# A change to a kernel

A Trainium2 kernel in Tile. Each change is traced through the code before it is run; then its result is given, and at the end why.

## The inputs

From the reference program:

~~~python
kernel_name = 'mk_macaron_d1_jaxref_r8_b4f904'
~~~

The reference program's inputs, by name, type and shape:

~~~text
L0_attn_u: float32 [8, 512, 128]
L0_attn_WA: float32 [128, 128]
L0_attn_WB: float32 [128, 128]
L0_attn_WAf: float32 [128, 128]
L0_attn_WBf: float32 [128, 128]
L0_attn_w1: float32 [1, 128]
L0_attn_w2: float32 [1, 128]
L0_attn_b: float32 [1]
L0_attn_Wc: float32 [1, 128]
L0_ffn_centroids: float32 [64, 128]
L0_ffn_expert_biases: float32 [64]
L0_ffn_Ws_up: float32 [128, 64]
L0_ffn_Ws_down: float32 [64, 128]
L0_ffn_W_up: float32 [64, 128, 64]
L0_ffn_W_down: float32 [64, 64, 128]
~~~

## The kernel

This version passes the check below.

~~~python
from collections import deque
from contextlib import ExitStack
import concourse.bass as bass
import concourse.tile as tile
from concourse import mybir
from concourse.bass_types import dram_disjoint_views
from concourse.masks import make_identity
from concourse._compat import with_exitstack
F32 = mybir.dt.float32
I32 = mybir.dt.int32
AF = mybir.ActivationFunctionType
ALU = mybir.AluOpType
AX = mybir.AxisListType
P = 128
EPS_LN = 1e-5
EPS_W = 1e-8
LOWEST = -3.4028234663852886e38
GROUP = 2
SCALE_LAG = 15
DOWN_LAG = 17
SCALE_END = 5
SHRINK = 40
CW_BUFS = 5
FIRST = 12
PREP_FAST = 50
HID_BUFS = DOWN_LAG + 2
CHUNKS = [(0, (5, 6, 7)), (1, (0, 1, 2))]
DENSE = [(0, s) for s in range(5)] + [(1, s) for s in range(3, 8)]
LATER_X = (2, 3, 4)
QUAD = 4
UNIT_LAG = 4
UNIT_PERIODS = (2, 1, 1)
POOL_RATE = 1.3
UNIT_RATE = 0.3
BACK_BUFS = 9
ADD_LAG = 4
@with_exitstack
def macaron_kernel(
    ctx: ExitStack,
    tc: tile.TileContext,
    x: bass.AP,
    wb: bass.AP,
    wbf: bass.AP,
    w1: bass.AP,
    w2: bass.AP,
    b: bass.AP,
    centroids: bass.AP,
    expert_biases: bass.AP,
    ws_up: bass.AP,
    ws_down: bass.AP,
    w_up: bass.AP,
    w_down: bass.AP,
    out: bass.AP,
):
    nc = tc.nc
    B, T, D = x.shape
    E, _, F = w_up.shape
    NT = T // P
    NP = E // 2
    NG = NP // GROUP
    D1 = D + 1
    K = 8
    H = T // 2
    NH = NT // 2
    assert D == P and 2 * F == P and E == F and NT == 4 and NP % GROUP == 0
    const = ctx.enter_context(tc.tile_pool(name="const", bufs=1))
    resid = ctx.enter_context(tc.tile_pool(name="resid", bufs=1))
    norm = ctx.enter_context(tc.tile_pool(name="norm", bufs=2))
    route = ctx.enter_context(tc.tile_pool(name="route", bufs=2))
    small = ctx.enter_context(tc.tile_pool(name="small", bufs=4))
    cwp = ctx.enter_context(tc.tile_pool(name="cwp", bufs=CW_BUFS))
    hid = ctx.enter_context(tc.tile_pool(name="hid", bufs=HID_BUFS))
    unit = ctx.enter_context(tc.tile_pool(name="unit", bufs=3))
    chunk = ctx.enter_context(tc.tile_pool(name="chunk", bufs=1))
    back = ctx.enter_context(tc.tile_pool(name="back", bufs=BACK_BUFS))
    dram = ctx.enter_context(tc.tile_pool(name="dram", bufs=2, space=bass.MemoryType.DRAM))
    ps_up = ctx.enter_context(tc.tile_pool(name="ps_up", bufs=3, space=bass.MemoryType.PSUM))
    ps_y = ctx.enter_context(tc.tile_pool(name="ps_y", bufs=1, space=bass.MemoryType.PSUM))
    ps_m = ctx.enter_context(tc.tile_pool(name="ps_m", bufs=1, space=bass.MemoryType.PSUM))
    ps_un = ctx.enter_context(tc.tile_pool(name="ps_un", bufs=3, space=bass.MemoryType.PSUM))
    ctx.enter_context(tc.manual_schedule())
    both = ps_m.tile([P, 2, H], F32, name="middle")
    middle = {"a": both[:, 0, :], "b": both[:, 1, :]}
    xs = [
        resid.tile([P, NT, D], F32, tag=f"x{s}", name=f"x{s}") for s in range(B)
    ]
    ident = const.tile([P, P], F32, name="ident")
    make_identity(nc, ident)
    minus_half = const.tile([P, NT], F32, name="minus_half")
    nc.gpsimd.memset(minus_half, -0.5)
    warm = const.tile([P, 1], F32, name="warm")
    nc.scalar.activation(warm, ident[:, 0:1], AF.Silu)
    def load_x(s, a=0, e=NT, by=nc.sync):
        src = x[s].rearrange("(n p) d -> p n d", p=P)
        by.dma_start(out=xs[s][:, a:e, :], in_=src[:, a:e, :])
    wup = const.tile([P, E, F], F32, name="wup")
    wdn = const.tile([P, E, D], F32, name="wdn")
    wsl = const.tile([P, 2, 2, F], F32, name="wsl")
    wsdn = const.tile([P, D], F32, name="wsdn")
    cent = const.tile([E, D], F32, name="cent")
    bias_bc = const.tile([P, E], F32, name="bias_bc")
    wb_sb = const.tile([D, D], F32, name="wb_sb")
    wbf_sb = const.tile([D, D], F32, name="wbf_sb")
    w12 = const.tile([P, 2, D], F32, name="w12")
    w12c = const.tile([D, 2], F32, name="w12c")
    b_bc = const.tile([P, 1], F32, name="b_bc")
    def load_up(e0, e1):
        nc.sync.dma_start(
            out=wup[:, e0:e1, :], in_=w_up[e0:e1].rearrange("e d f -> d e f")
        )
    def load_down(e0, e1, odd, by=nc.sync):
        dst = wdn.rearrange("f (q two) d -> two f q d", two=2)[odd]
        src = w_down[e0:e1].rearrange("(q two) f d -> two f q d", two=2)
        for k in range(2):
            by.dma_start(
                out=dst[k * F : (k + 1) * F, e0 // 2 : e1 // 2, :], in_=src[k ^ odd]
            )
    load_x(0, 0, NH)
    load_x(0, NH, NT)
    nc.sync.dma_start(out=cent, in_=centroids)
    for k in range(2):
        nc.sync.dma_start(out=wsl[:, k, k, :], in_=ws_up)
    load_up(0, E // 8)
    nc.sync.dma_start(out=bias_bc, in_=expert_biases.partition_broadcast(P))
    load_up(E // 8, E // 4)
    load_up(E // 4, E // 2)
    load_x(5)
    load_x(6)
    load_up(E // 2, 3 * E // 4)
    load_x(1)
    load_x(7)
    load_up(3 * E // 4, E)
    for k in range(2):
        nc.sync.dma_start(out=wsdn[k * F : (k + 1) * F, :], in_=ws_down)
    load_down(0, E // 2, 0)
    def load_rest():
        by = nc.scalar
        load_down(E // 2, E, 0, by)
        yield
        yield
        yield
        load_x(LATER_X[0], by=by)
        yield
        yield
        by.dma_start(out=wb_sb, in_=wb)
        by.dma_start(out=wbf_sb, in_=wbf)
        yield
        by.dma_start(out=w12[:, 0, :], in_=w1[0].partition_broadcast(P))
        by.dma_start(out=w12[:, 1, :], in_=w2[0].partition_broadcast(P))
        yield
        with nc.allow_non_contiguous_dma(reason="two columns, once"):
            by.dma_start(out=w12c[:, 0:1], in_=w1.rearrange("o d -> d o"))
            by.dma_start(out=w12c[:, 1:2], in_=w2.rearrange("o d -> d o"))
        by.dma_start(out=b_bc, in_=b.partition_broadcast(P))
        yield
        for s in LATER_X[1:]:
            load_x(s, by=by)
            yield
            yield
        for e in range(0, E, E // 4):
            load_down(e, e + E // 4, 1, by)
            yield
            yield
            yield
    def transposed(dst, src, rows):
        ps = ps_un.tile([P, 512], F32, tag="un", name="turn_ps")
        nc.tensor.transpose(ps[:, :rows], src, ident[:rows, :rows])
        nc.scalar.copy(dst, ps[:, :rows])
    turn_ps = ps_un.tile([P, 512], F32, tag="un", name="cent_ps")
    nc.tensor.transpose(turn_ps[:, :E], cent, ident[:E, :E])
    for k in range(2):
        nc.scalar.copy(wsl[:, k, 1 - k, :], turn_ps[:, :E])
    mix_b = const.tile([P, D1], F32, name="mix_b")
    mix_bf = const.tile([P, D1], F32, name="mix_bf")
    half_b = const.tile([P, 1], F32, name="half_b")
    def make_mix():
        for k, (dst, src) in enumerate(((mix_b, wb_sb), (mix_bf, wbf_sb))):
            transposed(dst[:, :D], src, D)
            ps = ps_un.tile([P, 512], F32, tag="un", name="gate_ps")
            nc.tensor.matmul(
                ps[:, 0:1], lhsT=src, rhs=w12c[:, k : k + 1], start=True, stop=True
            )
            nc.scalar.copy(dst[:, D:D1], ps[:, 0:1])
            yield
        nc.scalar.mul(half_b, b_bc, 0.5)
    G4 = max(len(seqs) for _, seqs in CHUNKS) * NT
    UNITS = G4 * K
    ones = const.tile([P, P], F32, name="ones")
    nc.gpsimd.memset(ones, 1.0)
    below = const.tile([P, P], F32, name="below")
    nc.gpsimd.memset(below, 0.0)
    nc.gpsimd.affine_select(
        out=below,
        in_=below,
        compare_op=ALU.is_ge,
        fill=1.0,
        base=0,
        pattern=[[-1, P]],
        channel_multiplier=1,
    )
    upto = const.tile([E, E], F32, name="upto")
    nc.gpsimd.tensor_tensor(upto, below[:E, :E], ident[:E, :E], ALU.add)
    count = const.tile([E, UNITS], F32, name="count")
    nc.gpsimd.iota(
        count,
        pattern=[[1, UNITS]],
        base=0,
        channel_multiplier=0,
        allow_small_or_imprecise_dtypes=True,
    )
    first_row = const.tile([E, UNITS], F32, name="first_row")
    nc.gpsimd.tensor_scalar(first_row, count, float(P), None, ALU.mult)
    own = const.tile([P, E], F32, name="own")
    nc.gpsimd.iota(
        own,
        pattern=[[P, E]],
        base=1,
        channel_multiplier=0,
        allow_small_or_imprecise_dtypes=True,
    )
    def stats(src, name, parts=1):
        st = small.tile([P, NT, nc.vector.BN_STATS_DIM], F32, tag="st", name=f"st_{name}")
        mv = small.tile([P, NT, nc.vector.BN_AGGR_DIM], F32, tag="mv", name=f"mv_{name}")
        rstd = small.tile([P, NT], F32, tag="rstd", name=f"rstd_{name}")
        for part in range(parts):
            js = range(part * NT // parts, (part + 1) * NT // parts)
            for j in js:
                nc.vector.bn_stats(st[:, j, :], src[:, j, :])
            for j in js:
                nc.vector.bn_aggr(mv[:, j, :], st[:, j, :])
            at = slice(js[0], js[-1] + 1)
            nc.gpsimd.tensor_scalar(rstd[:, at], mv[:, at, 1], EPS_LN, None, ALU.add)
            nc.gpsimd.tensor_tensor(rstd[:, at], rstd[:, at], minus_half[:, at], ALU.pow)
        return mv, rstd
    def normed(src, mv, rstd, name, keep):
        if keep is None:
            u = norm.tile([P, NT, D1], F32, tag="u", name=f"u_{name}")
        else:
            u = chunk.tile([P, NT, D1], F32, tag=f"su{keep}", name=f"u_{name}", bufs=1 if keep == "m" else 2)
        for j in range(NT):
            nc.vector.tensor_scalar(
                u[:, j, :D],
                src[:, j, :],
                mv[:, j, 0:1],
                rstd[:, j : j + 1],
                ALU.subtract,
                ALU.mult,
            )
        return u
    def turned(dst, src, name, parts=1):
        for part in range(parts):
            js = range(part * NT // parts, (part + 1) * NT // parts)
            ps = ps_un.tile([P, len(js) * P], F32, tag="un", name=f"ps_{name}_{part}")
            for n, j in enumerate(js):
                nc.tensor.transpose(ps[:, n * P : (n + 1) * P], src[:, j, :D], ident)
            dst(js[0] * P, (js[-1] + 1) * P, ps)
    def mix(s, stream, keep):
        xt = xs[s]
        mv, rstd = stats(xt, f"mix{s}")
        yield
        u = normed(xt, mv, rstd, f"mix{s}", None if keep is None else "m")
        for k, j in ((0, 0), (1, NT - 1)):
            ew = norm.tile([P, D], F32, tag="ew", name=f"ew{s}_{k}", bufs=1)
            nc.vector.tensor_tensor(ew, u[:, j, :D], w12[:, k, :], ALU.mult)
            nc.vector.tensor_reduce(u[:, j, D:D1], ew, AX.X, ALU.add)
        yield
        yield
        ut = norm.tile([P, T + 1], F32, tag=f"mix{stream}", name=f"mixt{s}", bufs=1)
        nc.gpsimd.memset(ut[:, 0:1], 0.0)
        nc.gpsimd.memset(ut[:, T : T + 1], 0.0)
        turned(lambda a, e, ps: nc.scalar.copy(ut[:, 1:T], ps[:, 1:T]), u, f"mixt{s}")
        yield
        yield
        for j in range(NT):
            pfb = middle[stream][:, :D1]
            nc.tensor.matmul(
                pfb, lhsT=ut[:, j * P : (j + 1) * P], rhs=mix_b, start=True, stop=False
            )
            nc.tensor.matmul(
                pfb, lhsT=ut[:, j * P + 1 : (j + 1) * P + 1], rhs=mix_bf, start=False, stop=True
            )
            if j in (0, NT - 1):
                at = 0 if j == 0 else P - 1
                nc.vector.scalar_tensor_tensor(
                    pfb, u[:, j, :], ident[:, at : at + 1], pfb, ALU.mult, ALU.add
                )
            gam = small.tile([P, 1], F32, tag="gam", name=f"gam{s}_{j}")
            nc.scalar.activation(gam, pfb[:, D:D1], AF.Tanh, bias=half_b, scale=0.5)
            yield
            sg = small.tile([P, 1], F32, tag="sg", name=f"sg{s}_{j}")
            nc.vector.tensor_scalar(sg, gam, 0.5, 0.5, ALU.mult, ALU.add)
            rest = small.tile([P, 1], F32, tag="rest", name=f"rest{s}_{j}")
            nc.vector.tensor_scalar(rest, gam, -0.5, 0.5, ALU.mult, ALU.add)
            nc.vector.scalar_tensor_tensor(
                xt[:, j, :], pfb[:, :D], sg, xt[:, j, :], ALU.mult, ALU.add
            )
            nc.vector.scalar_tensor_tensor(
                xt[:, j, :], u[:, j, :D], rest, xt[:, j, :], ALU.mult, ALU.add
            )
        yield
    items = DENSE
    uts = {}
    cw_ts = {}
    cw_tiles = {}
    finished = set()
    def load_cw(g):
        i, q = divmod(g, NG)
        t = cwp.tile([P, GROUP, T], F32, tag="cw", name=f"cw{g}")
        rows = cw_ts[i][:, GROUP * q : GROUP * (q + 1), :]
        for e in range(2):
            nc.sync.dma_start(
                out=t[e * F : (e + 1) * F, :, :].rearrange("p g t -> p (g t)"),
                in_=rows[e].rearrange("g t -> (g t)").partition_broadcast(F),
            )
        cw_tiles[g] = t
    cw_loaded = 0
    def load_cws(end):
        nonlocal cw_loaded
        while cw_loaded < min(end, len(items) * NG) and cw_loaded // NG in cw_ts:
            load_cw(cw_loaded)
            cw_loaded += 1
    class Item:
        pass
    def front(it, layer, s, name, parts=1, keep=None):
        if layer == 1:
            yield from mix(s, "a" if keep is None else "b", keep)
        mv, rstd = stats(xs[s], f"f{name}", parts)
        yield
        u = normed(xs[s], mv, rstd, f"f{name}", keep)
        it.u = u
        yield
        yield
        tag, bufs = ("ut", 2) if keep is None else ("mixb", 1)
        utt = norm.tile([P, T + 1], F32, tag=tag, name=f"ut{name}", bufs=bufs)
        ut = utt[:, :T]
        turned(lambda a, e, ps: nc.scalar.copy(ut[:, a:e], ps), u, f"ft{name}", parts)
        it.ut = ut
        yield
        sl = ps_un.tile([P, 2, H], F32, tag="un", name=f"sl{name}")
        tag, bufs = ("hsh", 2) if keep is None else ("hshb", 1)
        hsh = small.tile([P, H], F32, tag=tag, name=f"hsh{name}", bufs=bufs)
        lg = route.tile([P, H], F32, tag="lg", name=f"lg{name}")
        for k in range(2):
            nc.tensor.matmul(
                sl[:, k, :],
                lhsT=wsl[:, k, :, :].rearrange("d a f -> d (a f)"),
                rhs=ut[:, k * H : (k + 1) * H],
                start=True,
                stop=True,
            )
        for k in range(2):
            at, other = slice(k * F, (k + 1) * F), slice((1 - k) * F, (2 - k) * F)
            nc.vector.tensor_copy(lg[other, :], sl[other, k, :])
            nc.scalar.activation(hsh[at, :], sl[at, k, :], AF.Silu)
        it.hsh = hsh
        it.lg = lg
        yield
    def routing(it, name, half, stream, chosen=None):
        pa = middle[stream].rearrange("p (j e) -> p j e", j=NT)
        for j in range(NH):
            nc.tensor.transpose(
                pa[:, 2 * j : 2 * j + 2, :].rearrange("p c e -> p (c e)"),
                it.lg[:, j * P : (j + 1) * P],
                ident,
            )
        yield
        biased = route.tile([P, NT, E], F32, tag="biased", name=f"biased{name}")
        nc.vector.tensor_tensor(
            biased, pa, bias_bc.unsqueeze(1).to_broadcast([P, NT, E]), ALU.add
        )
        sig = route.tile([P, NT, E], F32, tag="rsig", name=f"rsig{name}")
        nc.scalar.activation(sig, pa, AF.Sigmoid)
        top = route.tile([P, NT, 8], F32, tag="top", name=f"top{name}")
        left = route.tile([P, NT, E], F32, tag="left", name=f"left{name}")
        for j in range(NT):
            nc.vector.max(top[:, j, :], biased[:, j, :])
        yield
        for j in range(NT):
            nc.vector.match_replace(left[:, j, :], top[:, j, :], biased[:, j, :], LOWEST)
        yield
        if chosen is None:
            chosen = left
        if it.cw is None:
            it.cw = route.tile([P, NT, E], F32, tag="cw", name=f"cwtok{name}")
        cw = it.cw
        nc.vector.tensor_tensor(chosen, left, biased, ALU.not_equal)
        nc.vector.tensor_tensor(cw, sig, chosen, ALU.mult)
        yield
        tot = small.tile([P, NT], F32, tag="tot", name=f"tot{name}")
        nc.vector.tensor_reduce(tot, cw, AX.X, ALU.add)
        nc.vector.tensor_scalar(tot, tot, EPS_W, None, ALU.add)
        inv = small.tile([P, NT], F32, tag="inv", name=f"inv{name}")
        nc.vector.reciprocal(inv, tot)
        if half != 1.0:
            nc.vector.tensor_scalar(inv, inv, half, None, ALU.mult)
        nc.vector.tensor_tensor(
            cw, cw, inv.unsqueeze(2).to_broadcast([P, NT, E]), ALU.mult
        )
        yield
    def shared_now(it, s, name):
        for k in range(2):
            rows = slice(k * F, (k + 1) * F)
            ps = ps_un.tile([P, NH, D], F32, tag="un", name=f"sh{name}_{k}")
            for j in range(NH):
                nc.tensor.matmul(
                    ps[:, j, :],
                    lhsT=it.hsh[rows, j * P : (j + 1) * P],
                    rhs=wsdn[rows, :],
                    start=True,
                    stop=True,
                )
            at = slice(k * NH, (k + 1) * NH)
            nc.vector.scalar_tensor_tensor(
                xs[s][:, at, :], ps, 0.5, xs[s][:, at, :], ALU.mult, ALU.add
            )
    def prep(i):
        layer, s = items[i]
        while layer == 1 and (0, s) not in finished:
            yield True
        it = Item()
        it.cw = None
        for _ in front(it, layer, s, i, 2 if i == 0 else 1):
            yield
        uts[i] = it.ut
        yield from routing(it, i, 1.0, "a")
        yield
        pc = ps_un.tile([P, H], F32, tag="un", name=f"pc{i}")
        for j in range(NH):
            nc.tensor.transpose(
                pc[:, j * P : (j + 1) * P],
                it.cw[:, 2 * j : 2 * j + 2, :].rearrange("p c e -> p (c e)"),
                ident,
            )
        cw_sb = route.tile([P, H], F32, tag="cw_sb", name=f"cw_sb{i}", bufs=1)
        nc.scalar.copy(cw_sb, pc)
        cw_t = dram.tile([2, NP, T], F32, tag="cw_t", name=f"cw_t{i}")
        for k in range(2):
            nc.sync.dma_start(
                out=cw_t[:, :, (1 - k) * H : (2 - k) * H].rearrange("two q t -> q two t"),
                in_=cw_sb[k * E : (k + 1) * E, :],
            )
        cw_ts[i] = cw_t
        yield
        shared_now(it, s, i)
    def done(layer, s, at=slice(0, NT)):
        finished.add((layer, s))
        if layer == 1:
            dst = out[s].rearrange("(n p) d -> p n d", p=P)
            nc.sync.dma_start(out=dst[:, at, :], in_=xs[s][:, at, :])
    def finish(i, yt):
        layer, s = items[i]
        parts = 2 if i == len(items) - 1 else 1
        for part in range(parts):
            js = range(part * NT // parts, (part + 1) * NT // parts)
            po = ps_un.tile([P, len(js), D], F32, tag="un", name=f"po{i}_{part}")
            for n, j in enumerate(js):
                nc.tensor.transpose(po[:, n, :], yt[:, j * P : (j + 1) * P], ident)
            at = slice(js[0], js[-1] + 1)
            nc.vector.tensor_tensor(xs[s][:, at, :], po, xs[s][:, at, :], ALU.add)
            done(layer, s, at)
    class Chunk:
        pass
    scatters = deque()
    gathers = deque()
    coming_units = deque()
    def token_tile(r):
        j, c = divmod(r, 2)
        return j + (2 if c == 0 else 0)
    def at_rows(column):
        rows = small.tile([P, 1], I32, tag="rows", name="rows", bufs=8)
        nc.vector.tensor_copy(rows, column)
        return bass.IndirectOffsetOnAxis(ap=rows, axis=0)
    def sorted_chunk(n):
        layer, seqs = CHUNKS[n]
        ch = Chunk()
        g4 = len(seqs) * NT
        ch.units = E + g4 * K
        more = g4 * K
        ch.rows = g4 * P * K
        ch.seqs, ch.layer, ch.n = seqs, layer, n
        xsort = nc.dram_tensor(f"xsort{n}", (ch.rows + P, D), F32, kind="Internal").ap()
        ch.xsort = xsort
        zeros = hid.tile([P, D], F32, tag="h", name=f"zeros{n}")
        nc.vector.tensor_scalar(zeros, ones, 0.0, None, ALU.mult)
        nc.sync.dma_start(out=xsort[ch.rows :, :], in_=zeros)
        ch.ysort = nc.dram_tensor(f"ysort{n}", (ch.units * P, D), F32, kind="Internal").ap()
        chosen = chunk.tile([P, G4, E], F32, tag="chosen", name=f"chosen{n}")
        weight = chunk.tile([P, G4, E], F32, tag="weight", name=f"weight{n}")
        sofar = chunk.tile([P, G4 + 1, E], F32, tag="sofar", name=f"sofar{n}")
        us = []
        nc.vector.tensor_scalar(sofar[:, 0, :], ones[:, :E], 0.0, None, ALU.mult)
        for q, s in enumerate(seqs):
            while layer == 1 and (0, s) not in finished:
                yield
            it = Item()
            it.cw = weight[:, q * NT : (q + 1) * NT, :]
            name = f"s{n}_{q}"
            for _ in front(it, layer, s, name, keep=q):
                yield
            us.append(it.u)
            shared_now(it, s, name)
            yield
            yield from routing(it, name, 0.5, "b", chosen[:, q * NT : (q + 1) * NT, :])
            for r in range(q * NT, (q + 1) * NT):
                nc.vector.tensor_tensor(
                    sofar[:, r + 1, :], sofar[:, r, :], chosen[:, r, :], ALU.add
                )
            yield
        cps = ps_un.tile([P, 512], F32, tag="un", name=f"cps{n}")
        nc.tensor.matmul(cps[:E, :P], lhsT=sofar[:, g4, :], rhs=ones, start=True, stop=True)
        crep = chunk.tile([E, P], F32, tag="crep", name=f"crep{n}")
        nc.scalar.copy(crep, cps[:E, :P])
        yield
        over = chunk.tile([E, G4], F32, tag="over", name=f"over{n}")
        nc.vector.tensor_scalar(
            over[:, 1:g4], first_row[:, 1:g4], crep[:, 0:1], None, ALU.is_lt
        )
        num = chunk.tile([E, 1], F32, tag="num", name=f"num{n}")
        nc.vector.tensor_reduce(num, over[:, 1:g4], AX.X, ALU.add)
        nrep = chunk.tile([E, P], F32, tag="nrep", name=f"nrep{n}")
        nc.vector.tensor_scalar(nrep, ones[:E, :], num, float(P), ALU.mult, ALU.mult)
        short = chunk.tile([E, 1], F32, tag="short", name=f"short{n}")
        nc.vector.tensor_tensor(short, crep[:, 0:1], nrep[:, 0:1], ALU.subtract)
        yield
        eps = ps_un.tile([P, 512], F32, tag="un", name=f"eps{n}")
        nc.tensor.matmul(eps[:E, 0:1], lhsT=upto, rhs=num, start=True, stop=True)
        nc.tensor.matmul(eps[:, E : 2 * E], lhsT=nrep, rhs=below[:E, :E], start=True, stop=True)
        end = chunk.tile([E, 1], F32, tag="end", name=f"end{n}")
        nc.vector.tensor_copy(end, eps[:E, 0:1])
        further = chunk.tile([P, E], F32, tag="further", name=f"further{n}")
        nc.vector.scalar_tensor_tensor(
            further, eps[:, E : 2 * E], float((E - 1) * P + 1), own, ALU.add, ALU.subtract
        )
        behind = chunk.tile([E, UNITS], F32, tag="behind", name=f"behind{n}")
        nc.vector.tensor_scalar(behind[:, :more], count[:, :more], end, None, ALU.is_ge)
        yield
        ups = ps_un.tile([P, 512], F32, tag="un", name=f"ups{n}")
        for at, lhsT, rhs in (
            (slice(0, E), crep[:, 0:1], below[:E, :E]),
            (slice(E, E + more), short, behind[:, :more]),
            (slice(E + UNITS, E + UNITS + more), ones[:E, 0:1], behind[:, :more]),
        ):
            nc.tensor.matmul(ups[0:1, at], lhsT=lhsT, rhs=rhs, start=True, stop=True)
        rowf = chunk.tile([1, UNITS], F32, tag="rowf", name=f"rowf{n}")
        nc.vector.scalar_tensor_tensor(
            rowf[:, :more],
            ups[0:1, E : E + more],
            float(P),
            first_row[0:1, :more],
            ALU.add,
            ALU.add,
        )
        ch.row = chunk.tile([1, E + UNITS], I32, tag="row", name=f"row{n}", bufs=2)
        nc.vector.tensor_copy(ch.row[:, :E], ups[0:1, :E])
        nc.vector.tensor_scalar(
            ch.row[:, E : E + more], rowf[:, :more], float(ch.rows), None, ALU.min
        )
        quads = more // QUAD
        ch.expert = chunk.tile([1, UNITS // QUAD, QUAD + 2], I32, tag="expert", name=f"expert{n}", bufs=2)
        nc.vector.tensor_scalar(
            ch.expert[:, :quads, :QUAD],
            ups[0:1, E + UNITS : E + UNITS + more].rearrange("o (q k) -> o q k", k=QUAD),
            float(E - 1),
            None,
            ALU.min,
        )
        nc.vector.tensor_scalar(
            ch.expert[:, :quads, QUAD:], ch.expert[:, :quads, 1:QUAD:2], 1, None, ALU.bitwise_xor
        )
        yield
        ch.place = []
        kept = []
        def ranks(pos, at, alone):
            nc.tensor.matmul(pos, lhsT=below, rhs=chosen[:, at, :], start=True, stop=False)
            nc.tensor.matmul(pos, lhsT=ones, rhs=sofar[:, at, :], start=False, stop=alone)
        views = dram_disjoint_views(xsort, g4 * K)
        strict = below[:E, :E].unsqueeze(1).to_broadcast([E, NT, E])
        for q, s in enumerate(seqs):
            at = slice(q * NT, (q + 1) * NT)
            pos = middle["b"].rearrange("p (j e) -> p j e", j=NT)
            ranks(pos, at, False)
            nc.tensor.matmul(pos, lhsT=crep, rhs=strict, start=False, stop=True)
            yield
            row_key = chunk.tile([P, NT, E], F32, tag="row_key", name=f"row_key{n}_{q}")
            nc.vector.scalar_tensor_tensor(
                row_key, pos, 1.0, chosen[:, at, :], ALU.add, ALU.mult
            )
            yield
            ranks(pos, at, True)
            yield
            key = chunk.tile([P, NT, E], F32, tag=f"key{q}", name=f"key{n}_{q}")
            nc.vector.scalar_tensor_tensor(
                key,
                pos,
                float(P),
                further.unsqueeze(1).to_broadcast([P, NT, E]),
                ALU.is_ge,
                ALU.mult,
            )
            nc.vector.tensor_tensor(key, key, pos, ALU.add)
            yield
            nc.vector.tensor_tensor(
                key, key, own.unsqueeze(1).to_broadcast([P, NT, E]), ALU.add
            )
            nc.vector.tensor_tensor(key, key, chosen[:, at, :], ALU.mult)
            yield
            best = chunk.tile([P, 2, NT, K], F32, tag=f"best{q}", name=f"best{n}_{q}")
            for k, t in enumerate((row_key, key)):
                for r in range(NT):
                    nc.vector.max(best[:, k, r, :], t[:, r, :])
                yield
            place = chunk.tile([P, 2, NT, K], I32, tag=f"place{q}", name=f"place{n}_{q}", bufs=2)
            nc.vector.tensor_scalar(place, best, -1.0, None, ALU.add)
            share = chunk.tile([P, NT, K], F32, tag=f"share{q}", name=f"share{n}_{q}", bufs=2)
            kept.append((key, best, share))
            ch.place.append((place, share))
            for r in range(NT):
                for k in range(K):
                    scatters.append(
                        lambda u=us[q], place=place, r=r, k=k, to=views[
                            (q * NT + r) * K + k
                        ]: scatter(u, place, r, k, to)
                    )
            yield
        scatters.append(lambda: coming_units.append(ch))
        for q, (key, best, share) in enumerate(kept):
            for r in range(NT):
                for k in range(K):
                    junk = small.tile([P, E], F32, tag="junk", name="junk", bufs=2)
                    nc.vector.scalar_tensor_tensor(
                        junk,
                        key[:, r, :],
                        best[:, 1, r, k : k + 1],
                        weight[:, q * NT + r, :],
                        ALU.is_equal,
                        ALU.mult,
                        accum_out=share[:, r, k : k + 1],
                    )
                    if k % 4 == 3:
                        yield
    def scatter(u, place, r, k, to):
        nc.gpsimd.indirect_dma_start(
            out=to,
            out_offset=at_rows(place[:, 0, r, k : k + 1]),
            in_=u[:, token_tile(r), :D],
            in_offset=None,
        )
    def load_unit(ch, g):
        un = Item()
        un.ch, un.g = ch, g
        un.first = g < E // QUAD
        at = slice(QUAD * g, QUAD * (g + 1))
        _, rows = nc.values_load_multi_w_load_instructions(
            ch.row[0:1, at],
            engines=[mybir.EngineType.SP],
            min_val=0,
            max_val=ch.rows,
            skip_runtime_bounds_check_because="the rows are at most the last one here",
        )
        un.x = hid.tile([P, QUAD, D], F32, tag="h", name=f"ux{ch.n}_{g}")
        for k in range(QUAD):
            nc.sync.dma_start(out=un.x[:, k, :], in_=ch.xsort[bass.ds(rows[k], P), :])
        return un
    def take(un, ks):
        if un.first:
            return
        if ks[0] == 0:
            _, un.experts = nc.values_load_multi_w_load_instructions(
                un.ch.expert[0:1, un.g - E // QUAD, :],
                engines=[mybir.EngineType.Activation],
                min_val=0,
                max_val=E - 1,
                skip_runtime_bounds_check_because="the experts are at most the last one here",
            )
            un.wu = unit.tile([P, QUAD, F], F32, tag="uwu", name=f"uwu{un.ch.n}_{un.g}")
            un.wd = unit.tile([P, QUAD // 2, D], F32, tag="uwd", name=f"uwd{un.ch.n}_{un.g}")
        for k in ks:
            q, half = divmod(k, 2)
            at = slice(half * F, (half + 1) * F)
            e = bass.ds(un.experts[k], 1)
            nc.scalar.copy(un.wu[:, k, :], wup[:, e, :].rearrange("p a f -> p (a f)"))
            e = bass.ds(un.experts[QUAD + q if half else k], 1)
            nc.scalar.copy(un.wd[at, q, :], wdn[at, e, :].rearrange("p a f -> p (a f)"))
    def turn_unit(un):
        ps = ps_un.tile([P, QUAD, P], F32, tag="un", name="unx")
        for k in range(QUAD):
            nc.tensor.transpose(ps[:, k, :], un.x[:, k, :], ident)
        un.xt = hid.tile([P, QUAD, P], F32, tag="h", name=f"uxt{un.ch.n}_{un.g}")
        nc.scalar.copy(un.xt, ps)
    def up_unit(un):
        ps = ps_un.tile([P, QUAD // 2, P], F32, tag="un", name="unh")
        for k in range(QUAD):
            q, half = divmod(k, 2)
            nc.tensor.matmul(
                ps[half * F : (half + 1) * F, q, :],
                lhsT=wup[:, QUAD * un.g + k, :] if un.first else un.wu[:, k, :],
                rhs=un.xt[:, k, :],
                start=True,
                stop=True,
            )
        un.h = unit.tile([P, QUAD // 2, P], F32, tag="uh", name=f"uh{un.ch.n}_{un.g}")
        nc.scalar.activation(un.h, ps, AF.Silu)
    def down_unit(un):
        two = [ps_un.tile([P, QUAD // 2, D], F32, tag="un", name="uny") for _ in range(2)]
        for k in range(QUAD):
            q, half = divmod(k, 2)
            rows = slice(half * F, (half + 1) * F)
            nc.tensor.matmul(
                two[half][:, q, :],
                lhsT=un.h[rows, q, :],
                rhs=wdn[rows, QUAD * un.g + 2 * q, :] if un.first else un.wd[rows, q, :],
                start=True,
                stop=True,
            )
        un.y = hid.tile([P, QUAD // 2, 2, D], F32, tag="h", name=f"uy{un.ch.n}_{un.g}")
        nc.scalar.copy(un.y[:, :, 0, :], two[0])
        nc.vector.tensor_copy(un.y[:, :, 1, :], two[1])
    def store_unit(un):
        dst = un.ch.ysort.rearrange("(u p) d -> p u d", p=P)
        nc.sync.dma_start(
            out=dst[:, QUAD * un.g : QUAD * (un.g + 1), :],
            in_=un.y.rearrange("p q a d -> p (q a) d"),
        )
        un.ch.stored += 1
        if un.ch.stored == un.ch.units // QUAD:
            combine(un.ch)
    sums = deque()
    def combine(ch):
        for q, s in enumerate(ch.seqs):
            place, share = ch.place[q]
            for r in range(NT):
                for k in range(K):
                    gathers.append(
                        lambda s=s, r=r, k=k, place=place, share=share: gather(
                            ch, s, r, k, place, share
                        )
                    )
    def gather(ch, s, r, k, place, share):
        t = back.tile([P, D], F32, tag="back", name="back")
        nc.gpsimd.indirect_dma_start(
            out=t,
            out_offset=None,
            in_=ch.ysort,
            in_offset=at_rows(place[:, 1, r, k : k + 1]),
        )
        def add():
            j = token_tile(r)
            nc.vector.scalar_tensor_tensor(
                xs[s][:, j, :], t, share[:, r, k : k + 1], xs[s][:, j, :], ALU.mult, ALU.add
            )
            if k == K - 1 and r == NT - 1:
                done(ch.layer, s)
        sums.append((step + ADD_LAG, add))
    hs = {}
    ys = {}
    later = {}
    def up(n):
        i, pair = divmod(n, NP)
        ph = ps_up.tile([P, T], F32, tag="ph", name=f"ph{n}")
        w = wup[:, 2 * pair : 2 * pair + 2, :].rearrange("d e f -> d (e f)")
        nc.tensor.matmul(ph, lhsT=w, rhs=uts[i], start=True, stop=True)
        h = hid.tile([P, T], F32, tag="h", name=f"h{n}")
        nc.scalar.activation(h, ph, AF.Silu)
        hs[n] = h
    def scale(n):
        group, g = divmod(n, GROUP)
        h = hs[n]
        nc.vector.tensor_tensor(h, h, cw_tiles[group][:, g, :], ALU.mult)
        if g == GROUP - 1:
            cw_tiles.pop(group)
            load_cws(group + CW_BUFS + 1)
    def down(n):
        i, pair = divmod(n, NP)
        if pair == 0:
            ys[i] = ps_y.tile([P, T], F32, tag="y", name=f"y{i}")
        nc.tensor.matmul(
            ys[i],
            lhsT=wdn[:, 2 * pair, :],
            rhs=hs.pop(n),
            start=pair == 0,
            stop=pair == NP - 1,
        )
        if pair == NP - 1:
            yt = hid.tile([P, T], F32, tag="h", name=f"yt{i}")
            y = ys.pop(i)
            if i == len(items) - 1:
                nc.scalar.mul(yt[:, :H], y[:, :H], 0.5)
                nc.vector.tensor_scalar(yt[:, H:], y[:, H:], 0.5, None, ALU.mult)
            else:
                nc.scalar.mul(yt, y, 0.5)
            later[n + 2] = lambda: finish(i, yt)
    total = len(items) * NP
    def beside():
        for n in range(len(CHUNKS)):
            yield from sorted_chunk(n)
    def unit_stages(un):
        return [
            (UNIT_LAG - 1, False, lambda: take(un, range(0, 2))),
            (UNIT_LAG, False, lambda: turn_unit(un)),
            (UNIT_LAG, False, lambda: take(un, range(2, QUAD))),
            (UNIT_LAG + 2, False, lambda: up_unit(un)),
            (UNIT_LAG + 4, True, lambda: down_unit(un)),
            (UNIT_LAG + 5, False, lambda: store_unit(un)),
        ]
    step = 0
    running = deque()
    credit = 0.0
    next_unit = 0
    current = None
    def run_units(before):
        nonlocal credit
        due = [r for r in running if r[:2] == (step + before, before)]
        for r in due:
            running.remove(r)
            r[2]()
            credit += UNIT_RATE
    def transfer():
        nonlocal credit
        if (scatters or gathers) and credit >= 1.0:
            (scatters or gathers).popleft()()
            credit -= 1.0
    def background():
        nonlocal step, credit, next_unit, current
        step += 1
        for run in (loading, prepping) + (prepping,) * (step > PREP_FAST):
            if run[0] is not None and next(run[0], run) is run:
                run[0] = None
        while sums and sums[0][0] <= step:
            sums.popleft()[1]()
        run_units(False)
        if current is None and coming_units:
            current = coming_units.popleft()
            kinds = (E // QUAD, current.units // QUAD - E // QUAD)
            current.order = sorted(
                range(sum(kinds)),
                key=lambda g: (g + 0.5) / kinds[0]
                if g < kinds[0]
                else (g - kinds[0] + 0.5) / kinds[1],
            )
            current.g = current.stored = 0
            next_unit = step + 3
        if current is not None and step >= next_unit:
            un = load_unit(current, current.order[current.g])
            running.extend((step + at, before, what) for at, before, what in unit_stages(un))
            current.g += 1
            if current.g == len(current.order):
                current = None
            next_unit = step + UNIT_PERIODS[(current.g if current else 0) % len(UNIT_PERIODS)]
        credit = min(credit + POOL_RATE, 3.0)
        transfer()
    prepping = [None]
    loading = [None]
    coming = prep(0)
    while 0 not in uts:
        next(coming)
    mixing = make_mix()
    n = scaled = downed = held = 0
    while downed < total:
        i, pair = divmod(n, NP)
        run_units(True)
        transfer()
        if n < total:
            if pair == 0 and i > 0 or i == 0 and pair == FIRST:
                for waits in coming or ():
                    if waits:
                        background()
                        run_units(True)
                if i in cw_ts:
                    load_cws(scaled // GROUP + CW_BUFS)
            if 0 in cw_ts and cw_loaded < CW_BUFS:
                load_cws(cw_loaded + 1)
            if i > 0 and pair == 1 or i == 0 and pair == FIRST:
                if i == 0:
                    load_cws(2)
                    loading[0] = load_rest()
                    prepping[0] = beside()
                coming = prep(i + 1) if i + 1 < len(items) else None
            up(n)
        nearer = min(max(0, n - SHRINK) // 2, SCALE_LAG - SCALE_END)
        while scaled < total and scaled <= n - SCALE_LAG + nearer:
            scale(scaled)
            scaled += 1
        transfer()
        while downed < total and downed <= n - DOWN_LAG + nearer - held:
            down(downed)
            held = int(downed % NP == NP - 1 and downed + 1 < total)
            if downed in later:
                later.pop(downed)()
            downed += 1
            if held:
                break
        else:
            held = 0
        if coming is not None and n < total:
            next(coming, None)
        if i == 1 and n < total:
            next(mixing, None)
        background()
        n += 1
    for k in sorted(later):
        later[k]()
    while prepping[0] or scatters or gathers or running or current or coming_units or sums:
        background()
        run_units(True)
_INS = [
    "L0_attn_u",
    "L0_attn_WB",
    "L0_attn_WBf",
    "L0_attn_w1",
    "L0_attn_w2",
    "L0_attn_b",
    "L0_ffn_centroids",
    "L0_ffn_expert_biases",
    "L0_ffn_Ws_up",
    "L0_ffn_Ws_down",
    "L0_ffn_W_up",
    "L0_ffn_W_down",
]
_OUTS = [((8, 512, 128), "float32")]
def kernel(**inputs):
    import numpy as _np
    import concourse.bacc as _bacc
    import concourse.tile as _tile
    from concourse import mybir as _mybir
    from concourse.bass_utils import run_bass_kernel_spmd as _run
    nc = _bacc.Bacc("TRN2", target_bir_lowering=False, num_devices=1)
    arrays, args = {}, []
    for name in _INS:
        a = _np.ascontiguousarray(inputs[name])
        arrays[f"in_{name}_dram"] = a
        args.append(nc.dram_tensor(f"in_{name}_dram", a.shape, _mybir.dt.from_np(a.dtype), kind="ExternalInput").ap())
    for i, (shape, dtype) in enumerate(_OUTS):
        dt = _mybir.dt.from_np(_np.dtype(dtype))
        args.append(nc.dram_tensor(f"out_{i}_dram", shape, dt, kind="ExternalOutput").ap())
    with _tile.TileContext(nc) as tc:
        macaron_kernel(tc, *args)
    r = _run(nc, [arrays], core_ids=[0])
    return r.results[0]["out_0_dram"]
~~~

## The check

Each version is built for the chip and then run in the instruction-level simulator with its race detector on. The run must end, and the outputs must be finite and agree with the reference within bounds. A version can fail by a data race, a semaphore race, a deadlock, NaN or inf, wrong values, a read of memory that it has not written, or a refusal by the build. The simulator fills memory that was never written with NaN and refuses most reads of bytes that still belong to an earlier tile. Tile gives a tile its slot at its first write; tiles of one tag take their slots in the order in which the code first writes them, while other ready work may be reordered; a deadlock over slots is found when the kernel is built. The race detector takes semaphore waits and drains, with what follows from them, as order. Queue order serves between TensorE's matmuls and transposes, except in the row-tile case below; on another engine it does not order a compute instruction's write after an earlier compute instruction's read, whatever the distance. It also counts as data races, when nothing orders them, two engines on one PSUM bank and 32-partition quadrant, reads included; two matmuls from different row tiles of one tiling mode into one bank and quadrant; and two Pool instructions in which different Q7 cores both read or both write the same 16 partitions, the cores being counted from each operand's start partition. A wait on an engine's compute instruction covers its earlier compute instructions. Most reads of SBUF or PSUM bytes last written under another tensor's name are refused, padding included.

## Change 1, to the kernel above

~~~diff
--- before.py
+++ after.py
@@ -124,15 +124,19 @@
     nc.sync.dma_start(out=bias_bc, in_=expert_biases.partition_broadcast(P))
     load_up(E // 8, E // 4)
     load_up(E // 4, E // 2)
-    load_x(5)
-    load_x(6)
     load_up(E // 2, 3 * E // 4)
-    load_x(1)
-    load_x(7)
-    load_up(3 * E // 4, E)
     for k in range(2):
         nc.sync.dma_start(out=wsdn[k * F : (k + 1) * F, :], in_=ws_down)
-    load_down(0, E // 2, 0)
+    load_up(3 * E // 4, E)
+    def load_next():
+        load_cws(1)
+        load_down(0, E // 8, 0)
+        load_x(5)
+        load_cws(2)
+        load_down(E // 8, E // 2, 0)
+        load_x(1)
+        load_x(6)
+        load_x(7)
     def load_rest():
         by = nc.scalar
         load_down(E // 2, E, 0, by)
@@ -256,8 +260,15 @@
             dst(js[0] * P, (js[-1] + 1) * P, ps)
     def mix(s, stream, keep):
         xt = xs[s]
+        ut = norm.tile([P, T + 1], F32, tag=f"mix{stream}", name=f"mixt{s}", bufs=1)
+        nc.gpsimd.memset(ut[:, 0:1], 0.0)
+        nc.gpsimd.memset(ut[:, T : T + 1], 0.0)
         mv, rstd = stats(xt, f"mix{s}")
         yield
+        yield
+        if keep is not None:
+            yield
+            yield
         u = normed(xt, mv, rstd, f"mix{s}", None if keep is None else "m")
         for k, j in ((0, 0), (1, NT - 1)):
             ew = norm.tile([P, D], F32, tag="ew", name=f"ew{s}_{k}", bufs=1)
@@ -265,9 +276,6 @@
             nc.vector.tensor_reduce(u[:, j, D:D1], ew, AX.X, ALU.add)
         yield
         yield
-        ut = norm.tile([P, T + 1], F32, tag=f"mix{stream}", name=f"mixt{s}", bufs=1)
-        nc.gpsimd.memset(ut[:, 0:1], 0.0)
-        nc.gpsimd.memset(ut[:, T : T + 1], 0.0)
         turned(lambda a, e, ps: nc.scalar.copy(ut[:, 1:T], ps[:, 1:T]), u, f"mixt{s}")
         yield
         yield
@@ -326,6 +334,11 @@
             yield from mix(s, "a" if keep is None else "b", keep)
         mv, rstd = stats(xs[s], f"f{name}", parts)
         yield
+        if parts == 1:
+            yield
+        if keep is not None:
+            yield
+            yield
         u = normed(xs[s], mv, rstd, f"f{name}", keep)
         it.u = u
         yield
@@ -816,7 +829,7 @@
             credit += UNIT_RATE
     def transfer():
         nonlocal credit
-        if (scatters or gathers) and credit >= 1.0:
+        if (scatters or gathers and len(sums) < BACK_BUFS) and credit >= 1.0:
             (scatters or gathers).popleft()()
             credit -= 1.0
     def background():
@@ -865,13 +878,14 @@
                     if waits:
                         background()
                         run_units(True)
-                if i in cw_ts:
+                if i == 0:
+                    load_next()
+                elif i in cw_ts:
                     load_cws(scaled // GROUP + CW_BUFS)
             if 0 in cw_ts and cw_loaded < CW_BUFS:
                 load_cws(cw_loaded + 1)
             if i > 0 and pair == 1 or i == 0 and pair == FIRST:
                 if i == 0:
-                    load_cws(2)
                     loading[0] = load_rest()
                     prepping[0] = beside()
                 coming = prep(i + 1) if i + 1 < len(items) else None
~~~

### Trace

1. Hunks in order.
(a) Start of the sync loads: `load_x(5)`, `load_x(6)`, `load_x(1)`, `load_x(7)` and `load_down(0, E // 2, 0)` leave; `wsdn` moves before the last `load_up`; a new `load_next` holds the moved loads and two `load_cws` calls.
(b) `mix`: `ut` (tags `mixa`, `mixb`, bufs=1) and its two Pool memsets move to the top; one extra yield after stats, three for the kept stream.
(c) `front`: one extra yield if `parts == 1`, two more if `keep` is set.
(d) `transfer`: gathers only while `len(sums) < BACK_BUFS`.
(e) Main loop: `load_next()` for i == 0 in place of the `load_cws` call; `load_cws(2)` leaves.

2. New names. `load_next` is defined before `load_cws`, which is a later local of the same function; the name is resolved at the call, in the main loop, where both exist. `load_cws` holds its own `nonlocal cw_loaded`. No unbound name.

3. When does `load_next` run, and does anything read its destinations earlier? The call sits under `i == 0 and pair == FIRST`, so n = 12. Before it, `up(0)` to `up(11)` read only `wup` and `uts[0]`. The first `down` needs n - 17 >= 0, so n = 17; it reads `wdn[:, 0, :]`. `load_down(0, 8, 0)` fills the even experts 0 to 6 on both 64-partition halves, `load_down(8, 32, 0)` 8 to 30. Pair 16 reads expert 32, from `load_down(E // 2, E, 0, by)` in `load_rest`, first advanced in the background of n = 12. All are traced before the reads, so Tile gives the waits.

4. `xs[1]` is read by `prep(1)`, which is created further down in the same n = 12 trip and first advanced after it; `xs[5]` by `beside()`, also set there, after the call. `prepping[0]` is None until then. `shared_now` of `prep(0)` reads `wsdn` at n = 6; its loads stay in the opening sequence. No moved read outruns its writer.

5. Are the cw groups still loaded for `scale(0)`? The starting loop stops at routing's first yield. n = 0 to 3 reach its yields 2 to 5, n = 4 the bare yield, n = 5 sets `cw_ts[0]`. Then `if 0 in cw_ts and cw_loaded < CW_BUFS` loads one at each of n = 6, 7, 8, 9, 10: five. At n = 12 `load_cws(1)` and `load_cws(2)` find `cw_loaded` = 5 and do nothing; the removed calls, with ends 5 and 2, did nothing there either. `scale(0)` at n = 15 finds group 0. Five tiles in five slots.

6. Can the sync queue lock? The moved loads go behind cw loads that wait for `cw_t`, hence for `prep(0)`'s routing. That work needs none of xs[1], xs[5] or `wdn`. The moved destinations are fresh bufs=1 tiles with no earlier reader. The chain has no edge back.

7. Early `ut` in `mix`. Could the tag's single slot still be held? `mixa` is used only by `mix` on stream a; the earlier mix's last readers are its `pfb` matmuls, traced before that generator ended. `mixb` alternates: mix's `ut`, then front's `utt`, whose readers are the transposed copy's `sl` matmuls inside `front`. The next `mix(s, "b", ...)` begins only after routing for the previous sequence. Within one sequence, `front` writes `utt` after `yield from mix` has returned. So each first write follows every access to the former occupant in code order, and the release wait points backwards.

8. Bytes of `ut`: memsets cover columns 0 and T, the copy covers 1 to T-1 from `ps[:, 1:T]`. Column 0 being zero and the copy starting at 1 are unchanged. The matmuls read j*P to (j+1)*P and one further, at most index T. All written under the new name. Pool memset and the ACT copy touch disjoint columns in SBUF; both cover 128 partitions from 0, so the Q7 cores keep to their own.

9. Longer life of `mv` and `rstd` (small, bufs=4). Could four later stats be traced between a kept stream's stats and its `normed`? The kept stream now has up to four yields, which is four backgrounds at one advance each, two when `step > PREP_FAST`. Stream a makes a mix stats and a front stats per prep. Worst: the catch-up `for waits in coming` runs both without a background, then `prep(i + 1)` starts at pair 1 and makes a third. That is three others beside one held: four tiles. A further one would come only after stream a's next mix, at least eleven yields on, when the held tile is long read. It fits.

10. Other tags over the longer yields. `lg`, `biased`, `rsig`, `top`, `left` are bufs=2 with one live per stream; the new yields precede their first writes. `ew` is used up with no yield. The mix `u` for the kept stream is `sum`, bufs=1, read only until mix ends. `su{q}` has two buffers, one per chunk. Does xs change between stats and the delayed `normed`? Within that sequence only mix's tail, `shared_now`, `finish` and the gather adds write it; those either precede the stats or follow in the same generator, and the layer-1 entries wait for `(0, s)` in `finished`.

11. PSUM `both`: a and b halves share one 2 KiB bank. Do shifted phases open two accumulation groups together? Every start/stop series, the `pfb` pair, `ranks` with the `strict` matmul, is traced without a yield inside. The Trainium skill's PSUM page says `first_mm` clears bits over the bank but not data, so finished values in the other half survive. Tile serialises engines per bank.

12. The gate in `transfer`: it parses as scatters or (gathers and the bound). With scatters present it pops a scatter, without them it pops a gather only if at most eight adds are pending. A ninth gather fills slot nine of `back`; a tenth waits for an `add`, popped in `background` after `ADD_LAG` steps. Both the waiting loop of `prep` and the closing loop call `background`, so `step` advances and `sums` drains. An empty `gathers` deque is falsy. No endless loop.

13. Delay of the side stream. Prep of a layer-1 item: 11 in mix, 6 in front, 5 in routing, then two: 24 yields, inside the 31 trips; otherwise the catch-up finishes it. Units start later, where `nearer` has already shrunk the h lag to 7: about 8 h tiles, 7 unit tiles and one or two `yt`, within 19. Each unit's own lags are untouched. `make_mix` runs at n = 32 on, after `load_rest` issued `wb` and `w12c`; chunk 1's mix comes near n = 80 or later. Chunk 0's `share` writes take some 24 yields, while its gathers wait for all 40 unit stores.

14. Weighing. No reordered access lacks its writer, and no slot wait points forward. The riskiest new access is the early memset into the single `mixb` slot; the order in which `sorted_chunk` runs `front` and then `routing` closes it. Next is the `mv` count of step 9, at the limit but not over. The forecast is that the version passes.

Verdict before the run: it passes the check (chance of passing: 89 in 100).

### Result

The version passed the check. It also gave the right result on a Trainium2 chip.

## Why change 1 passed

A near version deadlocked:

~~~text
DeadlockException: Deadlock detected!
Tile back_8547 (needed by I-8552, InstDMACopy from kernel.py::753) is waiting for a slot of tag 'back' (without tag= or offset=, a tile's tag is its name) of pool 'back' (bufs=9); all of that tag's slots are held by back_8323, back_8338, back_8349, back_8414, back_8429, back_8486, back_8492, back_8503, back_8532.
If the tiles on a line above must be live at the same time, raise bufs= for their tag or give some of them another tag.
  line 951, in kernel: with _tile.TileContext(nc) as tc:
~~~

From that version to this one:

~~~diff
--- before.py
+++ after.py
@@ -457,5 +457,5 @@
         shared_now(it, s, i)
     def done(layer, s, at=slice(0, NT)):
-        finished.add((layer, s)); print('finished',layer,s,'step',step)
+        finished.add((layer, s))
         if layer == 1:
             dst = out[s].rearrange("(n p) d -> p n d", p=P)
@@ -508,5 +508,5 @@
             it = Item()
             it.cw = weight[:, q * NT : (q + 1) * NT, :]
-            name = f"s{n}_{q}"; print('sprep',n,q,step)
+            name = f"s{n}_{q}"
             for _ in front(it, layer, s, name, keep=q):
                 yield
@@ -627,5 +627,5 @@
             share = chunk.tile([P, NT, K], F32, tag=f"share{q}", name=f"share{n}_{q}", bufs=2)
             kept.append((key, best, share))
-            ch.place.append((place, share)); print('placed',ch.n,q,'step',step)
+            ch.place.append((place, share))
             for r in range(NT):
                 for k in range(K):
@@ -737,5 +737,5 @@
         un.ch.stored += 1
         if un.ch.stored == un.ch.units // QUAD:
-            combine(un.ch); print('combine',un.ch.n,step)
+            combine(un.ch)
     sums = deque()
     def combine(ch):
@@ -769,5 +769,4 @@
     later = {}
     def up(n):
-        if n%NP==0: print('item',n//NP,'step',step)
         i, pair = divmod(n, NP)
         ph = ps_up.tile([P, T], F32, tag="ph", name=f"ph{n}")
@@ -831,5 +830,5 @@
     def transfer():
         nonlocal credit
-        if (scatters or gathers) and credit >= 1.0:
+        if (scatters or gathers and len(sums) < BACK_BUFS) and credit >= 1.0:
             (scatters or gathers).popleft()()
             credit -= 1.0
@@ -852,5 +851,5 @@
                 else (g - kinds[0] + 0.5) / kinds[1],
             )
-            current.g = current.stored = 0; print('units of',current.n,'from',step)
+            current.g = current.stored = 0
             next_unit = step + 3
         if current is not None and step >= next_unit:
@@ -878,5 +877,4 @@
                 for waits in coming or ():
                     if waits:
-                        print('FORCED', i, step)
                         background()
                         run_units(True)
@@ -951,5 +949,4 @@
     with _tile.TileContext(nc) as tc:
         macaron_kernel(tc, *args)
-    print('end step');raise SystemExit
     r = _run(nc, [arrays], core_ids=[0])
     return r.results[0]["out_0_dram"]
~~~

The place that could most easily break is tag `back`: `BACK_BUFS = 9` slots, each held from a `gather` until its `add()` reads the tile. `sums.append((step + ADD_LAG, add))` delays that add by four steps, while `transfer()` has three call sites per main-loop trip.

Credit decides. A step brings `POOL_RATE` 1.3, and `run_units` adds 0.3 for each of six stages per unit. At `UNIT_PERIODS` (2, 1, 1) that is about 4.5 stages, so about 2.65 credits a step while units run, and 10.6 over four: more than nine. `combine` waits for a chunk's last store, so gathers meet such steps only beside the other chunk's units; without units four steps bring 5.2.

The near version lacked the bound. Its message shows it: a tenth `back` tile waits, and the nine holders are listed. That its holders' adds stood later in the code than the tenth gather is likely; the message does not name the pair.

`gathers and len(sums) < BACK_BUFS` prevents this. At most eight adds are pending before a gather, so at most nine tiles await one, and `background()` pops due adds before its own transfer. The rule, from code and message: a slot must not need a release that waits for its next writer or for work queued behind that writer.

The kernel before this change had no such bound and passed; no line protected it, likely only its schedule.

The trace in hindsight. Step 12 decided it: the gate, at most eight pending adds, the tenth gather held back. It never counted the credits that make the gate necessary, and step 14 ranks "the early memset into the single `mixb` slot" as riskiest, though the near run failed on `back`.

Step 3 is false in "fills the even experts 0 to 6 on both 64-partition halves": `src[k ^ odd]` puts even experts on the lower half, odd ones on the upper, in slots 0 to 6. Step 10 is false in "only mix's tail, `shared_now`, `finish` and the gather adds write it": `load_x` writes `xs` too, before the stats. Its clause "follow in the same generator" is false as well: `finish` and the gather adds are traced outside it, from `later` and `sums`. None of these changes the outcome.

Step 13's "near n = 80" and tile counts are estimates. The pass settles the doubts of steps 7 and 9 for the build and simulator.

To carry over. Where a kernel defers the reader that frees a pool slot, count how many writers the issue rate can trace before that reader, including credit from other work, and look for a bound on pending readers no larger than `bufs`.
